# A change to a kernel

A Trainium2 kernel in raw Bass. Each change is traced through the code before it is run; then its result is given, and at the end why.

## The inputs

From the reference program:

~~~python
kernel_name = 'mk_adj_resnorm_d1_adj_r2_c05e53'
_drawn_inputs = setup_inputs
def setup_inputs(seed: int=0):
    np.random.seed(seed)
    _w = jnp.asarray
    def _rec_inputs():
        import jax
        import jax.numpy as jnp
        _gk = jax.random.key(seed)
        x = -0.0004039 + 1 * jax.random.normal(jax.random.fold_in(_gk, 1), (32, 256, 384), jnp.float32)
        _a = jax.random.bernoulli(jax.random.fold_in(_gk, 2), 0.03125, (32, 256, 256))
        _af = _a.astype(jnp.float32)
        adj = _af
        return (x, adj)
    x, adj = _rec_inputs()
    def _L0_gnn_setup():
        import jax, jax.numpy as jnp
        import numpy as np
        B, L, H = (8, 1024, 384)
        LN_EPS = 1e-12
        key = jax.random.key(seed)
        ks = jax.random.split(key, 10)
        hidden_state = jax.random.normal(ks[0], (B, L, H), dtype=jnp.float32)
        adjacency = jax.random.randint(ks[1], (B, L, L), 0, 2).astype(jnp.float32)
        bound = 1.0 / np.sqrt(H)
        W_left = jax.random.normal(ks[2], (H, H), dtype=jnp.float32) * np.sqrt(2.0 / (H + H))
        b_left = jax.random.uniform(ks[3], (H,), minval=-bound, maxval=bound, dtype=jnp.float32)
        W_self = jax.random.normal(ks[4], (H, H), dtype=jnp.float32) * np.sqrt(2.0 / (H + H))
        b_self = jax.random.uniform(ks[5], (H,), minval=-bound, maxval=bound, dtype=jnp.float32)
        W_right = jax.random.normal(ks[6], (H, H), dtype=jnp.float32) * np.sqrt(2.0 / (H + H))
        b_right = jax.random.uniform(ks[7], (H,), minval=-bound, maxval=bound, dtype=jnp.float32)
        gamma = jnp.ones((H,), dtype=jnp.float32)
        beta = jnp.zeros((H,), dtype=jnp.float32)
        return {'hidden_state': hidden_state, 'adjacency': adjacency, 'W_left': W_left, 'b_left': b_left, 'W_self': W_self, 'b_self': b_self, 'W_right': W_right, 'b_right': b_right, 'gamma': gamma, 'beta': beta}
    _L0_gnn_all = _L0_gnn_setup()
    _L0_gnn_in = {k: v for k, v in _L0_gnn_all.items() if k in ('W_left', 'b_left', 'W_self', 'b_self', 'W_right', 'b_right', 'gamma', 'beta')}
    del _L0_gnn_all
    return {'x': x, 'adj': adj, 'L0_gnn_W_left': _L0_gnn_in['W_left'], 'L0_gnn_b_left': _L0_gnn_in['b_left'], 'L0_gnn_W_self': _L0_gnn_in['W_self'], 'L0_gnn_b_self': _L0_gnn_in['b_self'], 'L0_gnn_W_right': _L0_gnn_in['W_right'], 'L0_gnn_b_right': _L0_gnn_in['b_right'], 'L0_gnn_gamma': _L0_gnn_in['gamma'], 'L0_gnn_beta': _L0_gnn_in['beta']}
def setup_inputs(seed=0):
    import zlib
    import numpy as np
    out = dict(_drawn_inputs(seed))
    spreads = {'L0_gnn_gamma': (1.0, 0.2), 'L0_gnn_beta': (0.0, 0.1)}
    factors = {'L0_gnn_b_self': 8.0}
    for name, (base, spread) in spreads.items():
        noise = np.random.default_rng([zlib.crc32(name.encode()), seed]).standard_normal(out[name].shape)
        drawn = base * np.exp(spread * noise) if base else spread * noise
        out[name] = jnp.asarray(drawn.astype(out[name].dtype))
    for name, factor in factors.items():
        out[name] = (out[name] * factor).astype(out[name].dtype)
    return out
~~~

## The kernel

This version passes the check below. Parts that the changes do not touch are left out, as marked.

~~~python
from contextlib import ExitStack
import concourse.bass as bass
from concourse import mybir
P = 128
UNROLL = 4
F32 = mybir.dt.float32
F32R = mybir.dt.float32r
ALU = mybir.AluOpType
ACT = mybir.ActivationFunctionType
AX = mybir.AxisListType.X
LN1_EPS = 1e-12
LN2_EPS = 1e-5
SUM_EPS = 1e-10
class Batch:
    def __init__(self, turn, u):
        self.turn, self.u = turn, u
        self.b = UNROLL * turn + u if isinstance(turn, int) else None
    def plus(self, d):
        return Batch(self.turn, self.u + d)
    def exists(self, batches):
        return self.b is None or 0 <= self.b < batches
    def n(self, per, c=0):
        return self.turn * (UNROLL * per) + (self.u * per + c)
    def slot(self, ring):
        return self.u % ring
    def loads(self, ring, c=0):
        return self.turn * (16 * UNROLL // ring) + 16 * (self.u // ring + c)
def every_batch(eng, batches, one):
    turns = batches // UNROLL
    for u in range(UNROLL):
        one(Batch(0, u))
    with eng.Fori(1, turns - 1) as turn:
        for u in range(UNROLL):
            one(Batch(turn, u))
    for u in range(UNROLL):
        one(Batch(turns - 1, u))
def gnn_resnorm(nc, x, x_t, adj, wt_left, b_left, wt_self, b_self, wt_right, b_right, gamma, beta, out):
    BATCHES, L, H = x.shape
    T = L // P
    C = H // P
    assert T == 2 and C == 3 and BATCHES % UNROLL == 0
    SCALE = 1.0 / float(H) ** 0.5
    LEFT, RIGHT, SELF = range(3)
    IN_FULL = 3
    BY_PE = 4
    WARM_UP = 6
    LARGEST = 3.0e38
    GROUPS = [(LEFT, 0), (LEFT, 1), (RIGHT, 0), (RIGHT, 1), (SELF, 0), (SELF, 1)]
    NG, NSPLIT, PBANKS = 6, 4, 4
    LAST_ORDER = [0, 1, 4, 2, 5, 3]
    VEC = 256
    BANK = 512
    R = 32
    Q = P // R
    FULL, MASK_LEFT, MASK_RIGHT = range(3)
    ATTEND = [
# ... lines 57 to 59 left out
    with ExitStack() as ctx:
        def sb(name, shape, dt=F32):
            return ctx.enter_context(nc.sbuf_tensor(name, shape, dt))
        def psum(name, shape):
            return ctx.enter_context(nc.psum_tensor(name, shape, F32))
        def sem(name):
            return ctx.enter_context(nc.semaphore(name))
        ident = sb("ident", [P, P])
        zeros = sb("zeros", [P, H], F32R)
        minus_half = sb("minus_half", [P, 2 * T])
# ... lines 70 to 72 left out
        bias = [sb(f"bias{w}", [P, H]) for w in range(3)]
# ... lines 74 to 92 left out
        dt_full = sb("dt_full", [P, 2, T * T, P], F32R)
        dt_left = sb("dt_left", [P, 2, T, P], F32R)
        dt_right = sb("dt_right", [P, 2, T, P], F32R)
        proj_hi = sb("proj_hi", [P, NSPLIT, H], F32R)
        proj_lo = sb("proj_lo", [P, NSPLIT, H], F32R)
        stats1 = sb("stats1", [P, T, 6])
        stats2 = sb("stats2", [P, T, 6])
        moments = sb("moments", [P, 2 * T, 2])
        sums = sb("sums", [P, T, T])
        denom = sb("denom", [P, T])
        eps = [sb(f"eps{i}", [P, 2 * T]) for i in range(2)]
        var_eps = sb("var_eps", [P, 2 * T])
        rstd = [sb(f"rstd{i}", [P, 2 * T]) for i in range(2)]
        shift = [sb(f"shift{i}", [P, 2 * T]) for i in range(2)]
        normed = sb("normed", [P, T, H])
        scaled = sb("scaled", [P, T, H])
        shifted = sb("shifted", [P, T, H])
        rows = sb("rows", [1, 2, H])
        rows_hi = sb("rows_hi", [1, 2, H], F32R)
        rows_lo = sb("rows_lo", [1, 2, H], F32R)
        ones_row = sb("ones_row", [1, P], F32R)
        ps_scores = psum("ps_scores", [P, T, BANK])
        ps_proj = [psum(f"ps_proj{i}", [P, BANK]) for i in range(PBANKS)]
        ps_ctx = psum("ps_ctx", [P, T, BANK])
        x_loaded = [sem(f"x_loaded{i}") for i in range(UNROLL)]
        xt_loaded = [sem(f"xt_loaded{i}") for i in range(UNROLL)]
        adj_loaded = [sem(f"adj_loaded{i}") for i in range(UNROLL)]
        first_xt_loaded = [sem(f"first_xt_loaded{c}") for c in range(C - 1)] + [xt_loaded[0]]
        left_loaded = [sem(f"left_loaded{c}") for c in range(C)]
        w_loaded = {RIGHT: sem("right_loaded"), SELF: sem("self_loaded")}
        rows_loaded = sem("rows_loaded")
        bias_loaded = [sem(f"bias_loaded{w}") for w in range(3)]
        ones_row_ready = sem("ones_row_ready")
        rows_hi_ready = sem("rows_hi_ready")
        rows_lo_ready = sem("rows_lo_ready")
        vectors_loaded = sem("vectors_loaded")
        stored = [sem(f"stored{i}") for i in range(2)]
        ident_zeroed = sem("ident_zeroed")
        ident_ready = sem("ident_ready")
        minus_half_ready = sem("minus_half_ready")
        zeros_ready = sem("zeros_ready")
        moments_ready = sem("moments_ready")
        w_hi_ready = sem("w_hi_ready")
# ... lines 136 to 160 left out
        diag_ready = sem("diag_ready")
        dt_lo_ready = sem("dt_lo_ready")
        proj_lo_ready = sem("proj_lo_ready")
        stats1_ready = sem("stats1_ready")
        moments1_ready = sem("moments1_ready")
        denom_ready = sem("denom_ready")
        eps_ready = sem("eps_ready")
        var_eps_ready = sem("var_eps_ready")
        shift_ready = sem("shift_ready")
        y_ready = sem("y_ready")
        stats2_ready = sem("stats2_ready")
        near_scaled_ready = sem("near_scaled_ready")
        near_shifted_ready = sem("near_shifted_ready")
        near_normed_ready = sem("near_normed_ready")
        near_var_ready = sem("near_var_ready")
        near_rstd_ready = sem("near_rstd_ready")
        last_moments_ready = sem("last_moments_ready")
        last_scaled_ready = sem("last_scaled_ready")
        last_shifted_ready = sem("last_shifted_ready")
        last_var_ready = sem("last_var_ready")
        last_rstd_ready = sem("last_rstd_ready")
        last_shift_ready = sem("last_shift_ready")
        last_centred_ready = sem("last_centred_ready")
        last_half_ready = sem("last_half_ready")
        moments2_ready = sem("moments2_ready")
        triangles_ready = sem("triangles_ready")
        rstd_ready = sem("rstd_ready")
        scaled_ready = [sem(f"scaled_ready{t}") for t in range(T)]
        shifted_ready = [sem(f"shifted_ready{t}") for t in range(T)]
        x_rows = x.rearrange("b (t p) h -> b p t h", p=P)
        xt_rows = x_t.rearrange("b (c p) l -> b p c l", p=P)
        adj_rows = adj.rearrange("b (t p) m -> b p t m", p=P)
        out_rows = out.rearrange("b (t p) h -> b p t h", p=P)
        def bank(at, g):
            assert UNROLL * NG % PBANKS == 0
            return (at.u * NG + g) % PBANKS
        dt_dram = nc.dram_tensor("dt_dram", [P, Q * T * T * R], F32, kind="Internal")
        cross_dram = nc.dram_tensor("cross_dram", [P, Q * T * T * R], F32, kind="Internal")
        dt_rows, cross_rows = (d.rearrange("(a c) (q e) -> q c a e", c=R, q=Q) for d in (dt_dram, cross_dram))
        def blocks(t):
            return ps_scores[:, t, 0:3 * P].rearrange("p (q k c) -> p q k c", q=Q, k=3)
        def exponentials(t):
            return ps_scores[:, t, 0:3 * P].rearrange("p (q e) -> p q e", q=Q)[:, :, R:3 * R]
        def last(at):
            return at.b == BATCHES - 1
        def order(at):
            return LAST_ORDER if last(at) else list(range(NG))
        block = ctx.enter_context(nc.Block())
        @block.sync
        def _(sp):
            def load(b, slot):
                sp.dma_start(x_sb[slot][:], x_rows[b]).then_inc(x_loaded[slot], 16)
                sp.dma_start(adj_sb[slot][:], adj_rows[b]).then_inc(adj_loaded[slot], 16)
            def load_xt(b, slot):
                sp.dma_start(xt_sb[slot][:], xt_rows[b]).then_inc(xt_loaded[slot], 16)
            def store_turned(at):
                sp.wait_ge(turned_ready, at.n(1, 0))
                sp.dma_start(dt_dram[:], turned[:]).then_inc(turned_stored, 16)
            def load_turned(at):
                sp.wait_ge(turned_stored, at.n(16, 0))
                for q in range(Q):
                    sp.dma_start(dt_raw[q * R:(q + 1) * R].rearrange("p a k r -> p a (k r)"), dt_rows[q]).then_inc(dt_loaded, 16)
            def store_cross(at):
                sp.wait_ge(cross_turned_ready, at.n(1, 1 - IN_FULL))
                sp.dma_start(cross_dram[:], cross_turned[:]).then_inc(cross_stored, 16)
            def load_cross(at):
                sp.wait_ge(cross_stored, at.n(16, 16 * (1 - IN_FULL)))
                for q in range(Q):
                    sp.dma_start(cross_raw[q * R:(q + 1) * R].rearrange("p a h e -> p a (h e)"), cross_rows[q]
                                 ).then_inc(cross_loaded, 16)
            w_rows = [wt.rearrange("(c p) e -> p c e", p=P) for wt in (wt_left, wt_right, wt_self)]
            def load_weight(w):
                sp.dma_start(w_raw[w][:], w_rows[w]).then_inc(w_loaded[w], 16)
            def load_bias(w):
                vector = (b_left, b_right, b_self)[w]
                sp.dma_start(bias[w][:, 0:H], vector.partition_broadcast(P)).then_inc(bias_loaded[w], 16)
            for c in range(C):
                sp.dma_start(xt_sb[0][:, c, :], xt_rows[0][:, c, :]).then_inc(first_xt_loaded[c], 16)
# ... lines 239 to 251 left out
            def store(at):
                sp.wait_ge(out_ready, at.n(T, T))
                sp.dma_start(out_rows[at.n(1)], out_sb[at.slot(2)][:]).then_inc(stored[at.slot(2)], 16)
            def one(at):
# ... lines 256 to 270 left out
                if ahead.exists(BATCHES):
                    if at.plus(-2).exists(BATCHES):
                        sp.wait_ge(y_ready, at.n(T, -T))
                    load(ahead.n(1), ahead.slot(UNROLL))
                if nxt.exists(BATCHES):
# ... lines 276 to 287 left out
            for t in range(T):
                sp.wait_ge(out_ready, final.n(T, t + 1))
                if t == T - 1:
                    sp.wait_ge(last_half_ready, 1)
                sp.dma_start(out_rows[BATCHES - 1][:, t, :], out_sb[final.slot(2)][:, t, :]).then_inc(stored[final.slot(2)], 16)
            for i in range(2):
                sp.wait_ge(stored[i], 16 * (BATCHES // 2 + (T - 1 if i == final.slot(2) else 0)))
        @block.tensor
        def _(pe):
            def xt(at, c, a, b):
                tile = xt_split[at.slot(UNROLL)]
                return tile[:, c, a:b], tile[:, c, L + a:L + b]
# ... lines 300 to 302 left out
                def products(c, pairs, clear):
                    for t in range(T):
                        stationary = xt(at, c, t * P, (t + 1) * P)
                        moving = [keys(m) for m in xt(at, c, 0, L)]
                        for i, j in pairs:
                            mm = nc.tensor.matmul(blocks(t)[:, :, 1:3, :], stationary[i], moving[j], start=clear,
                                                  stop=(c == C - 1 and j == 0 and i == 1), skip_group_check=True)
                    return mm
# ... lines 311 to 323 left out
            def first_turn(at):
                pe.wait_ge(delta_ready, T * T)
                pe.wait_ge(ident_ready, 1)
                for t in range(T):
                    for h in range(T):
                        k = T * t + h
                        mm = nc.tensor.transpose(ps_ctx[:, 1, k * P:(k + 1) * P], delta[:, t, h * P:(h + 1) * P], ident[:])
                mm.then_inc(first_dt_ready, 1)
            def open_bank(to):
                return nc.tensor.matmul(to, zeros[:, 0:P], zeros[:], start=True, stop=True)
            def open_context(at):
                pe.wait_ge(dt_lo_ready, 1)
                open_bank(ps_ctx[:, 1, 0:H]).then_inc(ctx_opened, 1)
            def keys(tile, n=T):
                return tile.rearrange("p (h q c) -> p q h c", q=Q, h=n)
# ... lines 339 to 351 left out
            def product(at, g, c, clear=False):
                w, t = GROUPS[g]
                hi, lo = xt(at, c, t * P, (t + 1) * P)
                for i, (stationary, moving) in enumerate(((hi, w_hi), (hi, w_lo), (lo, w_hi))):
                    mm = nc.tensor.matmul(ps_proj[bank(at, g)][:, 0:H], stationary, moving[w][:, c, :], start=(clear and i == 0), stop=True,
                                          skip_group_check=True)
                return mm
# ... lines 359 to 371 left out
            def project_both(at, w):
                for c in range(C):
                    pe.wait_ge(w_lo_ready[w], c + 1)
                    for t in range(T):
                        product(at, GROUPS.index((w, t)), c, c == 0)
                pe.wait_ge(rows_lo_ready, 1)
                for t in range(T):
                    for row in (rows_hi, rows_lo):
                        mm = nc.tensor.matmul(ps_proj[bank(at, GROUPS.index((w, t)))][:, 0:H], ones_row[:], row[:, w, :], start=False,
                                              stop=True, skip_group_check=True)
                    mm.then_inc(proj_ready, 1)
# ... lines 383 to 433 left out
        def _(act):
            def split_xt(at):
                act.wait_ge(xt_loaded[at.slot(UNROLL)], at.loads(UNROLL, 1))
                nc.scalar.activation(xt_split[at.slot(UNROLL)][:, :, 0:L], xt_sb[at.slot(UNROLL)][:], ACT.Copy).then_inc(xt_hi_ready, 1)
            def split_first_xt():
                for c in range(C):
                    act.wait_ge(first_xt_loaded[c], 16)
                    nc.scalar.activation(xt_split[0][:, c, 0:L], xt_sb[0][:, c, :], ACT.Copy).then_inc(xt_hi_ready, 1)
            def split_weight(w, c):
                if w == LEFT:
                    act.wait_ge(left_loaded[c], 16)
                elif c == 0:
                    act.wait_ge(w_loaded[w], 16)
                nc.scalar.activation(w_hi[w][:, c, :], w_raw[w][:, c, :], ACT.Copy).then_inc(w_hi_ready, 1)
            def split_rows():
                act.wait_ge(rows_loaded, 32)
                nc.scalar.activation(rows_hi[:], rows[:], ACT.Copy).then_inc(rows_hi_ready, 1)
            def exps(at):
                act.wait_ge(neg_max_ready, at.n(T, T))
                for t in range(T):
                    nc.scalar.activation(exponentials(t), exponentials(t), ACT.Exp,
                                         bias=neg_max[:, t:t + 1], scale=-1.0,
                                         accum_out=z_sum[at.slot(2)][:, t:t + 1]).then_inc(exp_ready, 1)
            def seed_proj(at, g):
                w, t = GROUPS[g]
                if at.b == (0 if w == SELF else 1) and t == 0:
                    act.wait_ge(bias_loaded[w], 16)
                if g >= PBANKS:
                    act.wait_ge(proj_lo_ready, at.n(NSPLIT, g - PBANKS + 1))
                elif g + 2 < NSPLIT:
                    act.wait_ge(proj_lo_ready, at.n(NSPLIT, g + 2 + 1 - NSPLIT))
                else:
                    act.wait_ge(ctx_seeded, at.n(T, g + 2 + 1 - NSPLIT - T))
                nc.scalar.activation(ps_proj[bank(at, g)][:, 0:H], bias[w][:], ACT.Copy).then_inc(proj_seeded, 1)
            def split_proj(at, g):
                act.wait_ge(proj_ready, at.n(NG, order(at).index(g) + 1))
                nc.scalar.activation(proj_hi[:, g, 0:H], ps_proj[bank(at, g)][:, 0:H], ACT.Copy).then_inc(proj_hi_ready, 1)
            def split_delta(at):
                if at.b == 0:
                    act.wait_ge(first_dt_ready, 1)
                    nc.scalar.activation(dt_full[:, 0, :, :].rearrange("p k e -> p (k e)"), ps_ctx[:, 1, :], ACT.Copy).then_inc(dt_hi_ready, 1)
                else:
                    act.wait_ge(dt_loaded, at.n(64, 0))
                    act.wait_ge(ctx_ready, at.n(T, 0))
                    nc.scalar.activation(dt_full[:, 0, :, :].rearrange("p k (a r) -> p k a r", a=Q),
                                         dt_raw[:].rearrange("p a k r -> p k a r"), ACT.Copy).then_inc(dt_hi_ready, 1)
            def seed_ctx(at, t):
                act.wait_ge(proj_ready, at.n(NG, order(at).index(NSPLIT + t) + 1))
                if t == 0:
                    act.wait_ge(diag_ready, at.n(T, T))
                if at.b == 0:
                    act.wait_ge(ctx_opened, t + 1)
                nc.scalar.activation(ps_ctx[:, t, 0:H], ps_proj[bank(at, NSPLIT + t)][:, 0:H], ACT.Copy,
                                     scale=diag[at.slot(2)][:, t:t + 1]).then_inc(ctx_seeded, 1)
            def normalise(at):
                act.wait_ge(shift_ready, at.n(1, 1))
                for t in range(T):
                    nc.scalar.activation(normed[:, t, :], ps_ctx[:, t, 0:H], ACT.Identity, bias=shift[at.slot(2)][:, t:t + 1],
                                         scale=rstd[at.slot(2)][:, t:t + 1]).then_inc(normed_ready, 1)
            def outputs(at):
                nxt = at.plus(1).slot(2)
                act.wait_ge(shift_ready, at.n(1, 2))
                if at.plus(-2).exists(BATCHES):
                    act.wait_ge(stored[at.slot(2)], at.loads(2, 0))
                for t in range(T):
                    nc.scalar.activation(out_sb[at.slot(2)][:, t, :], y_sb[at.slot(2)][:, t, :], ACT.Identity,
                                         bias=shift[nxt][:, T + t:T + t + 1], scale=rstd[nxt][:, T + t:T + t + 1]
                                         ).then_inc(out_ready, 1)
            first = Batch(0, 0)
            for w, vector in ((LEFT, b_left), (RIGHT, b_right)):
                act.dma_start(rows[:, w, :], vector.partition_broadcast(1)).then_inc(rows_loaded, 16)
            split_first_xt()
            for c in range(C):
# ... lines 507 to 528 left out
            def one(at):
# ... lines 530 to 533 left out
                if last(at):
# ... lines 535 to 537 left out
                    split_proj(at, 1)
                    act.wait_ge(shift_ready, before.n(1, 1))
                    nc.scalar.activation(normed[:, 1, :], ps_ctx[:, 1, 0:H], ACT.Identity, bias=shift[before.slot(2)][:, 1:2],
                                         scale=rstd[before.slot(2)][:, 1:2]).then_inc(near_normed_ready, 1)
                    seed_proj(at, 5)
                    act.wait_ge(near_scaled_ready, 1)
                    seed_ctx(at, 0)
                    split_proj(at, 2)
                    outputs(second)
                    act.wait_ge(near_normed_ready, 1)
                    seed_ctx(at, 1)
                    split_proj(at, 3)
                    return
                if at.b != 1:
                    split_delta(at)
                split_proj(at, 0)
                if at.b == 1:
                    normalise(before)
                    split_xt(ahead)
                    exps(nxt)
                    split_proj(at, 1)
                    seed_proj(at, 4)
                    split_delta(at)
                    split_proj(at, 2)
                    seed_proj(at, 5)
                else:
                    normalise(before)
                    split_proj(at, 1)
                    seed_proj(at, 4)
                    if nxt.exists(BATCHES):
                        exps(nxt)
                    split_proj(at, 2)
                    seed_proj(at, 5)
                split_proj(at, 3)
                seed_ctx(at, 0)
                if nxt.exists(BATCHES):
                    seed_proj(nxt, 0)
                    seed_proj(nxt, 1)
                if third.exists(BATCHES):
                    split_xt(third)
                seed_ctx(at, 1)
                if nxt.exists(BATCHES):
                    seed_proj(nxt, 2)
                if second.exists(BATCHES):
                    outputs(second)
                if nxt.exists(BATCHES):
                    seed_proj(nxt, 3)
            every_batch(act, BATCHES, one)
            end = Batch(BATCHES // UNROLL, 0)
            outputs(end.plus(-2))
            final = end.plus(-1)
            y, to = y_sb[final.slot(2)], out_sb[final.slot(2)]
            rs, sh = rstd[end.slot(2)], shift[end.slot(2)]
            act.wait_ge(stored[final.slot(2)], final.loads(2, 0))
            act.wait_ge(last_shift_ready, 1)
            nc.scalar.activation(to[:, 0, :], y[:, 0, :], ACT.Identity, bias=sh[:, T:T + 1], scale=rs[:, T:T + 1]).then_inc(out_ready, 1)
            act.wait_ge(last_centred_ready, 1)
            act.wait_ge(last_rstd_ready, 4)
            nc.scalar.activation(to[:, 1, VEC:H], shifted[:, 1, VEC:H], ACT.Copy, scale=rs[:, T + 1:T + 2]).then_inc(out_ready, 1)
        @block.vector
        def _(dve):
            def split_xt(at):
                dve.wait_ge(xt_hi_ready, at.n(1, C))
                tile = xt_split[at.slot(UNROLL)]
                nc.vector.tensor_tensor(tile[:, :, L:2 * L], xt_sb[at.slot(UNROLL)][:], tile[:, :, 0:L].bitcast(F32),
                                        ALU.subtract).then_inc(xt_lo_ready, 1)
            def turn_cross(at):
                dve.wait_ge(cross_ready, at.n(1, 1 - IN_FULL))
                if at.b != IN_FULL:
                    dve.wait_ge(cross_stored, at.n(16, -16 * IN_FULL))
                nc.vector.transpose(cross_turned[:].rearrange("p (q h t r) -> p t q h r", q=Q, t=T, r=R),
                                    ps_scores[:, :, 0:3 * P].rearrange("p t (q k c) -> p t q k c", q=Q, k=3)[:, :, :, 1:3, :]
                                    ).then_inc(cross_turned_ready, 1)
            def finish_scores(at):
                in_full = at.b is not None and at.b < IN_FULL
                if in_full:
                    dve.wait_ge(scores_ready, at.n(1, 1))
                    nc.vector.memset(gate[:], 0.0)
                else:
                    dve.wait_ge(cross_loaded, at.n(64, 64 * (1 - IN_FULL)))
                    own = cross_raw[:].rearrange("p a h (t r) -> p a (h t) r", t=T)[:, :, 0::T + 1, :].rearrange("p a t r -> p t a r")
                    square = ps_scores[:, :, 0:3 * P].rearrange("p t (q k c) -> p t q k c", q=Q, k=3)[:, :, :, 0, :]
                    nc.vector.tensor_tensor(own, own, square, ALU.add).then_inc(own_added, 1)
                    dve.wait_ge(own_added, at.n(1, 1 - IN_FULL))
                    nc.vector.memset(gate[:], 0.0)
                for t in range(T):
                    ps = exponentials(t)
                    other = cross_raw[:, :, t, :]
                    if in_full:
                        other = zeros[:, 0:L].bitcast(F32).rearrange("p (q e) -> p q e", q=Q)
                    nc.vector.tensor_tensor_reduce(ps, ps, other, -SCALE, LARGEST, ALU.add, ALU.min, neg_max[:, t:t + 1]
                                                   ).then_inc(neg_max_ready, 1)
            def deltas(at):
                dve.wait_ge(adj_loaded[at.slot(UNROLL)], at.loads(UNROLL, 1))
                dve.wait_ge(exp_ready, at.n(T, T))
                for t in range(T):
                    for h in range(T):
                        d, a = (tile[:, t, h * P:(h + 1) * P].rearrange("p (q c) -> p q c", q=Q) for tile in (delta, adj_sb[at.slot(UNROLL)]))
                        nc.vector.scalar_tensor_tensor(d, blocks(t)[:, :, 1 + h, :], 1.0, a, ALU.mult, ALU.mult,
                                                       accum_out=sums[:, t, h:h + 1]).then_inc(delta_ready, 1)
            def turn(at):
                dve.wait_ge(delta_ready, at.n(T * T, T * T))
                if at.b != 1:
                    dve.wait_ge(turned_stored, at.n(16, -16))
                nc.vector.transpose(turned[:].rearrange("p (q k r) -> p k q r", q=Q, k=T * T),
                                    delta[:].rearrange("p t (h q c) -> p (t h) q c", q=Q, c=R)).then_inc(turned_ready, 1)
            def diagonal(at):
                dve.wait_ge(delta_ready, at.n(T * T, T * T))
                nc.vector.scalar_tensor_tensor(denom[:], z_sum[at.slot(2)][:], SUM_EPS, sums[:, :, 0], ALU.mult, ALU.add
                                               ).then_inc(denom_ready, 1)
                one_diagonal(at, 0)
                dve.wait_ge(denom_ready, at.n(2, 1))
                nc.vector.tensor_tensor(denom[:], denom[:], sums[:, :, 1], ALU.add).then_inc(denom_ready, 1)
                one_diagonal(at, 1)
                dve.wait_ge(denom_ready, at.n(2, 2))
                nc.vector.scalar_tensor_tensor(eps[at.slot(2)][:, 0:T], denom[:], LN1_EPS, denom[:], ALU.mult, ALU.mult
                                               ).then_inc(eps_ready, 1)
            def one_diagonal(at, t):
                nc.vector.scalar_tensor_tensor(on_diag[:, t, :], delta[:, t, t * P:(t + 1) * P], 1.0, ident[:],
                                               ALU.mult, ALU.mult, accum_out=diag[at.slot(2)][:, t:t + 1]
                                               ).then_inc(diag_ready, 1)
            def split_proj(at, g):
                dve.wait_ge(proj_hi_ready, at.n(NSPLIT, g + 1))
                nc.vector.tensor_tensor(proj_lo[:, g, 0:H], ps_proj[bank(at, g)][:, 0:H],
                                        proj_hi[:, g, 0:H].bitcast(F32), ALU.subtract).then_inc(proj_lo_ready, 1)
            def split_delta(at):
                dve.wait_ge(dt_hi_ready, at.n(1, 1))
                if at.b == 0:
                    lo, hi = (dt_full[:, half, :, :].rearrange("p k e -> p (k e)") for half in (1, 0))
                    nc.vector.tensor_tensor(lo, ps_ctx[:, 1, :], hi.bitcast(F32), ALU.subtract).then_inc(dt_lo_ready, 1)
                    return
                lo, hi = (dt_full[:, half, :, :].rearrange("p k (a r) -> p k a r", a=Q) for half in (1, 0))
                nc.vector.tensor_tensor(lo, dt_raw[:].rearrange("p a k r -> p k a r"), hi.bitcast(F32),
                                        ALU.subtract).then_inc(dt_lo_ready, 1)
            def context_stats(at, t):
                dve.wait_ge(ctx_ready, at.n(T, t + 1))
                nc.vector.bn_stats(stats1[:, t, :], ps_ctx[:, t, 0:H]).then_inc(stats1_ready, 1)
            def norm_variances(at):
                dve.wait_ge(stats1_ready, at.n(T, T))
                nc.vector.memset(gate[:], 0.0)
                for t in range(T):
                    nc.vector.bn_aggr(moments[:, t, :], stats1[:, t, :]).then_inc(moments1_ready, 1)
            def norm_var_eps(at, moments1, moments2):
                dve.wait_ge(moments1_ready, moments1)
                if moments2 is not None:
                    dve.wait_ge(moments2_ready, moments2)
                dve.wait_ge(eps_ready, moments1_eps(at))
                nc.vector.tensor_tensor(var_eps[:], moments[:, :, 1], eps[at.slot(2)][:], ALU.add).then_inc(var_eps_ready, 1)
            def moments1_eps(at):
                return at.n(1, 1)
            def norm_shift(at):
                dve.wait_ge(rstd_ready, at.n(1, 1))
                nc.vector.scalar_tensor_tensor(shift[at.slot(2)][:], moments[:, :, 0], -1.0, rstd[at.slot(2)][:], ALU.mult, ALU.mult
                                               ).then_inc(shift_ready, 1)
            def residual(at, t):
                dve.wait_ge(shifted_ready[t], at.n(1, 1))
                if t == 0:
                    dve.wait_ge(x_loaded[at.slot(UNROLL)], at.loads(UNROLL, 1))
                nc.vector.scalar_tensor_tensor(y_sb[at.slot(2)][:, t, :], shifted[:, t, :], 0.0, x_sb[at.slot(UNROLL)][:, t, :],
                                               ALU.max, ALU.add).then_inc(y_ready, 1)
            def residual_stats(at, t):
                dve.wait_ge(y_ready, at.n(T, t + 1))
                nc.vector.bn_stats(stats2[:, t, :], y_sb[at.slot(2)][:, t, :]).then_inc(stats2_ready, 1)
            def residual_moments(at):
                for t in range(T):
                    nc.vector.bn_aggr(moments[:, T + t, :], stats2[:, t, :]).then_inc(moments2_ready, 1)
            def split_rows():
                dve.wait_ge(rows_hi_ready, 1)
                nc.vector.tensor_tensor(rows_lo[:], rows[:], rows_hi[:].bitcast(F32), ALU.subtract).then_inc(rows_lo_ready, 1)
            def split_weight(w, c):
                dve.wait_ge(w_hi_ready, C * w + c + 1)
                nc.vector.tensor_tensor(w_lo[w][:, c, :], w_raw[w][:, c, :], w_hi[w][:, c, :].bitcast(F32), ALU.subtract
                                        ).then_inc(w_lo_ready[w], 1)
            nc.vector.memset(zeros[:].bitcast(F32), 0.0).then_inc(zeros_ready, 1)
            nc.vector.memset(ones_row[:].bitcast(F32), 1.0).then_inc(ones_row_ready, 1)
            for i in range(2):
                nc.vector.memset(eps[i][:], LN2_EPS)
            nc.vector.memset(moments[:], 1.0).then_inc(moments_ready, 1)
            first = Batch(0, 0)
            for c in range(C):
# ... lines 718 to 727 left out
            deltas(first)
            split_xt(first.plus(1))
            split_proj(first, 0)
            split_weight(SELF, 0)
            dve.wait_ge(ident_ready, 1)
            diagonal(first)
            split_weight(SELF, 1)
            split_weight(SELF, 2)
            split_proj(first, 1)
            split_delta(first)
            finish_scores(first.plus(1))
            split_xt(first.plus(2))
            for g in range(2, NSPLIT):
                split_proj(first, g)
            deltas(first.plus(1))
            turn(first.plus(1))
            def centre(t, ready):
                nc.vector.scalar_tensor_tensor(scaled[:, t, :], ps_ctx[:, t, 0:H], moments[:, t, 0:1], gamma_sb[:],
                                               ALU.subtract, ALU.mult).then_inc(ready, 1)
            def scale(at, t, ready):
                nc.vector.scalar_tensor_tensor(shifted[:, t, :], scaled[:, t, :], rstd[at.slot(2)][:, t:t + 1], beta_sb[:],
                                               ALU.mult, ALU.add).then_inc(ready, 1)
            def add_x(at, t):
                nc.vector.scalar_tensor_tensor(y_sb[at.slot(2)][:, t, :], shifted[:, t, :], 0.0, x_sb[at.slot(UNROLL)][:, t, :],
                                               ALU.max, ALU.add).then_inc(y_ready, 1)
            def finish_near(before, at):
                norm_var_eps(before, before.n(T, T), before.plus(-1).n(T, T))
                centre(0, near_scaled_ready)
                split_proj(at, 0)
                norm_shift(before)
                split_delta(at)
                split_proj(at, 1)
                dve.wait_ge(x_loaded[before.slot(UNROLL)], before.loads(UNROLL, 1))
                dve.wait_ge(near_scaled_ready, 1)
                scale(before, 0, near_shifted_ready)
                dve.wait_ge(near_shifted_ready, 1)
                add_x(before, 0)
                residual_stats(before, 0)
                split_proj(at, 2)
                dve.wait_ge(shifted_ready[1], before.n(1, 1))
                add_x(before, 1)
                context_stats(at, 0)
            def one(at):
                before, second = at.plus(-1), at.plus(-2)
                nxt, ahead, third = at.plus(1), at.plus(2), at.plus(3)
                if at.b == 0:
                    context_stats(at, 0)
# ... lines 775 to 777 left out
                if last(at):
                    finish_near(before, at)
                    return
                norm_var_eps(before, before.n(T, T), second.n(T, T) if second.exists(BATCHES) else None)
                if at.b == 1:
                    diagonal(at)
                    norm_shift(before)
                    split_proj(at, 0)
                    finish_scores(nxt)
                    split_xt(ahead)
# ... lines 788 to 793 left out
                    residual_stats(before, 0)
                    split_proj(at, 3)
                    turn_cross(ahead)
                else:
                    split_delta(at)
                    norm_shift(before)
                    split_proj(at, 0)
                    if nxt.exists(BATCHES):
                        finish_scores(nxt)
                    split_proj(at, 1)
                    if nxt.exists(BATCHES):
                        deltas(nxt)
                        turn(nxt)
                    split_proj(at, 2)
                    split_proj(at, 3)
                    residual(before, 0)
                    residual_stats(before, 0)
                    if ahead.exists(BATCHES):
                        turn_cross(ahead)
                residual(before, 1)
                residual_stats(before, 1)
                if nxt.exists(BATCHES):
                    diagonal(nxt)
                if third.exists(BATCHES):
                    split_xt(third)
                dve.wait_ge(stats2_ready, before.n(T, T))
                context_stats(at, 0)
                residual_moments(before)
            every_batch(dve, BATCHES, one)
            end = Batch(BATCHES // UNROLL, 0)
            final, second = end.plus(-1), end.plus(-2)
            own, nxt = final.slot(2), end.slot(2)
            def last_variance(t):
                dve.wait_ge(stats1_ready, final.n(T, t + 1))
                nc.vector.bn_aggr(moments[:, t, :], stats1[:, t, :]).then_inc(last_moments_ready, 1)
                dve.wait_ge(last_moments_ready, t + 1)
            def last_add(t):
                dve.wait_ge(last_scaled_ready, t + 1)
                scale(final, t, last_shifted_ready)
                dve.wait_ge(last_shifted_ready, t + 1)
                add_x(final, t)
            def last_moments(t):
                dve.wait_ge(stats2_ready, final.n(T, t + 1))
                nc.vector.bn_aggr(moments[:, T + t, :], stats2[:, t, :]).then_inc(moments2_ready, 1)
                dve.wait_ge(moments2_ready, final.n(T, t + 1))
            def last_var_eps(k):
                nc.vector.tensor_tensor(var_eps[:, k:k + 1], moments[:, k, 1:2], eps[own][:, k:k + 1], ALU.add).then_inc(last_var_ready, 1)
            last_variance(0)
            last_var_eps(0)
            dve.wait_ge(vectors_loaded, 2 * 16)
            dve.wait_ge(near_shifted_ready, 1)
            centre(0, last_scaled_ready)
            near = second
            residual_stats(near, 1)
            dve.wait_ge(stats2_ready, near.n(T, T))
            residual_moments(near)
            dve.wait_ge(moments2_ready, near.n(T, T))
            nc.vector.tensor_tensor(var_eps[:, T:2 * T], moments[:, T:2 * T, 1], eps[own][:, T:2 * T], ALU.add).then_inc(near_var_ready, 1)
            dve.wait_ge(x_loaded[final.slot(UNROLL)], final.loads(UNROLL, 1))
            dve.wait_ge(out_ready, final.n(T, -T))
            dve.wait_ge(last_rstd_ready, 1)
            last_add(0)
            dve.wait_ge(near_rstd_ready, 1)
            nc.vector.scalar_tensor_tensor(shift[own][:, T:2 * T], moments[:, T:2 * T, 0], -1.0, rstd[own][:, T:2 * T],
                                           ALU.mult, ALU.mult).then_inc(shift_ready, 1)
            residual_stats(final, 0)
            split_proj(final, 3)
            last_moments(0)
            last_var_eps(T)
            context_stats(final, 1)
            last_variance(1)
            last_var_eps(1)
            centre(1, last_scaled_ready)
            dve.wait_ge(last_rstd_ready, 2)
            nc.vector.scalar_tensor_tensor(shift[nxt][:, T:T + 1], moments[:, T, 0:1], -1.0, rstd[nxt][:, T:T + 1],
                                           ALU.mult, ALU.mult).then_inc(last_shift_ready, 1)
            dve.wait_ge(last_rstd_ready, 3)
            last_add(1)
            residual_stats(final, 1)
            last_moments(1)
            last_var_eps(T + 1)
            nc.vector.tensor_scalar(shifted[:, 1, :], y_sb[own][:, 1, :], moments[:, T + 1, 0:1], None, ALU.subtract
                                    ).then_inc(last_centred_ready, 1)
            dve.wait_ge(stored[own], final.loads(2, 0))
            dve.wait_ge(last_rstd_ready, 4)
            dve.wait_ge(last_centred_ready, 1)
            nc.vector.tensor_scalar(out_sb[own][:, 1, 0:VEC], shifted[:, 1, 0:VEC], rstd[nxt][:, T + 1:T + 2], None, ALU.mult
                                    ).then_inc(last_half_ready, 1)
        @block.gpsimd
        def _(pool):
            nc.gpsimd.memset(ident[:], 0.0).then_inc(ident_zeroed, 1)
            nc.gpsimd.memset(minus_half[:], -0.5).then_inc(minus_half_ready, 1)
            pool.wait_ge(ident_zeroed, 1)
            nc.gpsimd.affine_select(out=ident[:], in_=ident[:], compare_op=ALU.not_equal, fill=1.0, base=0,
                                    pattern=[[-1, P]], channel_multiplier=1).then_inc(ident_ready, 1)
            pool.wait_ge(minus_half_ready, 1)
            def triangles(at):
                for t in range(T):
                    for to, sign in ((dt_left, 1), (dt_right, -1)):
                        nc.gpsimd.affine_select(out=to[:, :, t, :], in_=dt_full[:, :, (T + 1) * t, :].bitcast(F32), compare_op=ALU.is_gt,
                                                fill=0.0, base=0, pattern=[[0, 2], [-sign, P]], channel_multiplier=sign
                                                ).then_inc(triangles_ready, 1)
            def power(at):
                pool.wait_ge(var_eps_ready, at.n(1, 1))
                nc.gpsimd.tensor_tensor(rstd[at.slot(2)][:], var_eps[:], minus_half[:], ALU.pow).then_inc(rstd_ready, 1)
            def gamma_of(at, t):
                if at.b == 0 and t == 0:
                    pool.wait_ge(vectors_loaded, 2 * 16)
                pool.wait_ge(normed_ready, at.n(T, t + 1))
                nc.gpsimd.tensor_tensor(scaled[:, t, :], normed[:, t, :], gamma_sb[:], ALU.mult).then_inc(scaled_ready[t], 1)
            def beta_of(at, t):
                pool.wait_ge(scaled_ready[t], at.n(1, 1))
                nc.gpsimd.tensor_tensor(shifted[:, t, :], scaled[:, t, :], beta_sb[:], ALU.add).then_inc(shifted_ready[t], 1)
            def one(at):
                before = at.plus(-1)
                if before.exists(BATCHES):
                    power(before)
                if at.b == 1:
                    gamma_of(before, 0)
                    beta_of(before, 0)
                pool.wait_ge(dt_lo_ready, at.n(1, 1))
                if before.exists(BATCHES) and at.b != 1 and not last(at):
                    gamma_of(before, 0)
                triangles(at)
                if last(at):
                    pool.wait_ge(near_normed_ready, 1)
                    nc.gpsimd.tensor_tensor(scaled[:, 1, :], normed[:, 1, :], gamma_sb[:], ALU.mult).then_inc(scaled_ready[1], 1)
                    beta_of(before, 1)
                    return
                if before.exists(BATCHES):
                    if at.b != 1:
                        beta_of(before, 0)
                    gamma_of(before, 1)
                    beta_of(before, 1)
            every_batch(pool, BATCHES, one)
            end = Batch(BATCHES // UNROLL, 0)
            def one_power(to, k, n, ready):
                nc.gpsimd.tensor_tensor(to[:, k:k + n], var_eps[:, k:k + n], minus_half[:, k:k + n], ALU.pow).then_inc(ready, 1)
            own, nxt = rstd[end.plus(-1).slot(2)], rstd[end.slot(2)]
            pool.wait_ge(last_var_ready, 1)
            one_power(own, 0, 1, last_rstd_ready)
            pool.wait_ge(near_var_ready, 1)
            one_power(own, T, T, near_rstd_ready)
            pool.wait_ge(last_var_ready, 2)
            one_power(nxt, T, 1, last_rstd_ready)
            pool.wait_ge(last_var_ready, 3)
            one_power(own, 1, 1, last_rstd_ready)
            pool.wait_ge(last_var_ready, 4)
            one_power(nxt, T + 1, 1, last_rstd_ready)
_INS = ["x", "x_t", "adj", "L0_gnn_W_left", "L0_gnn_b_left", "L0_gnn_W_self", "L0_gnn_b_self", "L0_gnn_W_right",
        "L0_gnn_b_right", "L0_gnn_gamma", "L0_gnn_beta"]
def kernel(**inputs):
    import numpy as _np
    import concourse.bacc as _bacc
    from concourse import mybir as _mybir
    from concourse.bass_utils import run_bass_kernel_spmd as _run
    nc = _bacc.Bacc("TRN2", target_bir_lowering=False, num_devices=1)
    arrays, args = {}, []
    for name in _INS:
        a = _np.asarray(inputs["x" if name == "x_t" else name])
        a = _np.ascontiguousarray(a.swapaxes(-1, -2) if "_W_" in name or name == "x_t" else a)
        arrays[f"in_{name}"] = a
        args.append(nc.dram_tensor(f"in_{name}", a.shape, _mybir.dt.from_np(a.dtype), kind="ExternalInput").ap())
    shape = arrays["in_x"].shape
    out = nc.dram_tensor("out_dram", shape, _mybir.dt.float32, kind="ExternalOutput").ap()
    gnn_resnorm(nc, *args, out)
    r = _run(nc, [arrays], core_ids=[0])
    return r.results[0]["out_dram"]
~~~

## The check

Each version is built for the chip and then run in the instruction-level simulator with its race detector on. The run must end, and the outputs must be finite and agree with the reference within bounds. A version can fail by a data race, a semaphore race, a deadlock, NaN or inf, wrong values, a read of memory that it has not written, or a refusal by the build. The simulator fills memory that was never written with NaN and refuses most reads of bytes that still belong to an earlier tile. The race detector takes semaphore waits and drains, with what follows from them, as order. Queue order serves between TensorE's matmuls and transposes, except in the row-tile case below; on another engine it does not order a compute instruction's write after an earlier compute instruction's read, whatever the distance. It also counts as data races, when nothing orders them, two engines on one PSUM bank and 32-partition quadrant, reads included; two matmuls from different row tiles of one tiling mode into one bank and quadrant; and two Pool instructions in which different Q7 cores both read or both write the same 16 partitions, the cores being counted from each operand's start partition. A wait on an engine's compute instruction covers its earlier compute instructions. Most reads of SBUF or PSUM bytes last written under another tensor's name are refused, padding included.

## Change 1, to the kernel above

~~~diff
--- before.py
+++ after.py
@@ -111,6 +111,10 @@
         rows_hi = sb("rows_hi", [1, 2, H], F32R)
         rows_lo = sb("rows_lo", [1, 2, H], F32R)
         ones_row = sb("ones_row", [1, P], F32R)
+        y_sum = sb("y_sum", [P, 1])
+        minus_mean = sb("minus_mean", [P, 1])
+        squares = sb("squares", [P, 1])
+        squares_var = sb("squares_var", [P, 1])
         ps_scores = psum("ps_scores", [P, T, BANK])
         ps_proj = [psum(f"ps_proj{i}", [P, BANK]) for i in range(PBANKS)]
         ps_ctx = psum("ps_ctx", [P, T, BANK])
@@ -179,6 +183,9 @@
         last_shifted_ready = sem("last_shifted_ready")
         last_var_ready = sem("last_var_ready")
         last_rstd_ready = sem("last_rstd_ready")
+        minus_mean_ready = sem("minus_mean_ready")
+        squares_ready = sem("squares_ready")
+        squares_var_ready = sem("squares_var_ready")
         last_shift_ready = sem("last_shift_ready")
         last_centred_ready = sem("last_centred_ready")
         last_half_ready = sem("last_half_ready")
@@ -584,11 +591,21 @@
                     seed_proj(nxt, 3)
             every_batch(act, BATCHES, one)
             end = Batch(BATCHES // UNROLL, 0)
-            outputs(end.plus(-2))
-            final = end.plus(-1)
+            final, second = end.plus(-1), end.plus(-2)
             y, to = y_sb[final.slot(2)], out_sb[final.slot(2)]
             rs, sh = rstd[end.slot(2)], shift[end.slot(2)]
+            act.wait_ge(y_ready, final.n(T, 1))
+            nc.scalar.activation(minus_mean[:], y_sum[:], ACT.Copy, scale=-1.0 / H).then_inc(minus_mean_ready, 1)
+            act.wait_ge(scaled_ready[0], end.plus(-3).n(1, 1))
+            act.wait_ge(minus_mean_ready, 1)
+            nc.scalar.activation(normed[:, 0, :], y[:, 0, :], ACT.Square, bias=minus_mean[:], accum_out=squares[:]).then_inc(squares_ready, 1)
+            act.wait_ge(squares_ready, 1)
+            nc.scalar.activation(squares_var[:], squares[:], ACT.Identity, bias=eps[final.slot(2)][:, T:T + 1], scale=1.0 / H
+                                 ).then_inc(squares_var_ready, 1)
+            outputs(second)
             act.wait_ge(stored[final.slot(2)], final.loads(2, 0))
+            act.wait_ge(last_rstd_ready, 3)
+            nc.scalar.activation(sh[:, T:T + 1], minus_mean[:], ACT.Copy, scale=rs[:, T:T + 1]).then_inc(last_shift_ready, 1)
             act.wait_ge(last_shift_ready, 1)
             nc.scalar.activation(to[:, 0, :], y[:, 0, :], ACT.Identity, bias=sh[:, T:T + 1], scale=rs[:, T:T + 1]).then_inc(out_ready, 1)
             act.wait_ge(last_centred_ready, 1)
@@ -747,9 +764,9 @@
             def scale(at, t, ready):
                 nc.vector.scalar_tensor_tensor(shifted[:, t, :], scaled[:, t, :], rstd[at.slot(2)][:, t:t + 1], beta_sb[:],
                                                ALU.mult, ALU.add).then_inc(ready, 1)
-            def add_x(at, t):
+            def add_x(at, t, total=None):
                 nc.vector.scalar_tensor_tensor(y_sb[at.slot(2)][:, t, :], shifted[:, t, :], 0.0, x_sb[at.slot(UNROLL)][:, t, :],
-                                               ALU.max, ALU.add).then_inc(y_ready, 1)
+                                               ALU.max, ALU.add, accum_out=total).then_inc(y_ready, 1)
             def finish_near(before, at):
                 norm_var_eps(before, before.n(T, T), before.plus(-1).n(T, T))
                 centre(0, near_scaled_ready)
@@ -827,15 +844,15 @@
                 dve.wait_ge(stats1_ready, final.n(T, t + 1))
                 nc.vector.bn_aggr(moments[:, t, :], stats1[:, t, :]).then_inc(last_moments_ready, 1)
                 dve.wait_ge(last_moments_ready, t + 1)
-            def last_add(t):
+            def last_add(t, total=None):
                 dve.wait_ge(last_scaled_ready, t + 1)
                 scale(final, t, last_shifted_ready)
                 dve.wait_ge(last_shifted_ready, t + 1)
-                add_x(final, t)
-            def last_moments(t):
-                dve.wait_ge(stats2_ready, final.n(T, t + 1))
-                nc.vector.bn_aggr(moments[:, T + t, :], stats2[:, t, :]).then_inc(moments2_ready, 1)
-                dve.wait_ge(moments2_ready, final.n(T, t + 1))
+                add_x(final, t, total)
+            def last_moments():
+                dve.wait_ge(stats2_ready, final.n(T, 1))
+                nc.vector.bn_aggr(moments[:, T + 1, :], stats2[:, 1, :]).then_inc(moments2_ready, 1)
+                dve.wait_ge(moments2_ready, final.n(T, 1))
             def last_var_eps(k):
                 nc.vector.tensor_tensor(var_eps[:, k:k + 1], moments[:, k, 1:2], eps[own][:, k:k + 1], ALU.add).then_inc(last_var_ready, 1)
             last_variance(0)
@@ -852,25 +869,19 @@
             dve.wait_ge(x_loaded[final.slot(UNROLL)], final.loads(UNROLL, 1))
             dve.wait_ge(out_ready, final.n(T, -T))
             dve.wait_ge(last_rstd_ready, 1)
-            last_add(0)
+            last_add(0, y_sum[:])
+            split_proj(final, 3)
             dve.wait_ge(near_rstd_ready, 1)
             nc.vector.scalar_tensor_tensor(shift[own][:, T:2 * T], moments[:, T:2 * T, 0], -1.0, rstd[own][:, T:2 * T],
                                            ALU.mult, ALU.mult).then_inc(shift_ready, 1)
-            residual_stats(final, 0)
-            split_proj(final, 3)
-            last_moments(0)
-            last_var_eps(T)
             context_stats(final, 1)
             last_variance(1)
             last_var_eps(1)
             centre(1, last_scaled_ready)
             dve.wait_ge(last_rstd_ready, 2)
-            nc.vector.scalar_tensor_tensor(shift[nxt][:, T:T + 1], moments[:, T, 0:1], -1.0, rstd[nxt][:, T:T + 1],
-                                           ALU.mult, ALU.mult).then_inc(last_shift_ready, 1)
-            dve.wait_ge(last_rstd_ready, 3)
             last_add(1)
             residual_stats(final, 1)
-            last_moments(1)
+            last_moments()
             last_var_eps(T + 1)
             nc.vector.tensor_scalar(shifted[:, 1, :], y_sb[own][:, 1, :], moments[:, T + 1, 0:1], None, ALU.subtract
                                     ).then_inc(last_centred_ready, 1)
@@ -935,10 +946,10 @@
             pool.wait_ge(near_var_ready, 1)
             one_power(own, T, T, near_rstd_ready)
             pool.wait_ge(last_var_ready, 2)
-            one_power(nxt, T, 1, last_rstd_ready)
+            one_power(own, 1, 1, last_rstd_ready)
+            pool.wait_ge(squares_var_ready, 1)
+            nc.gpsimd.tensor_tensor(nxt[:, T:T + 1], squares_var[:], minus_half[:, 0:1], ALU.pow).then_inc(last_rstd_ready, 1)
             pool.wait_ge(last_var_ready, 3)
-            one_power(own, 1, 1, last_rstd_ready)
-            pool.wait_ge(last_var_ready, 4)
             one_power(nxt, T + 1, 1, last_rstd_ready)
 _INS = ["x", "x_t", "adj", "L0_gnn_W_left", "L0_gnn_b_left", "L0_gnn_W_self", "L0_gnn_b_self", "L0_gnn_W_right",
         "L0_gnn_b_right", "L0_gnn_gamma", "L0_gnn_beta"]
~~~

### Trace

1. The diff, in order.
- SBUF: `y_sum`, `minus_mean`, `squares`, `squares_var`, each `[P, 1]` F32.
- Semaphores: `minus_mean_ready`, `squares_ready`, `squares_var_ready`.
- ACT tail: mean, squares and variance of the final batch's tile 0 are made before `outputs(second)`; ACT then writes `sh[:, T:T + 1]`.
- `add_x` and `last_add` take `total`, passed as `accum_out`.
- `last_moments` serves only tile 1, with counts `final.n(T, 1)`.
- DVE tail: tile 0's statistics, moments, variance and shift go; `split_proj(final, 3)` moves up.
- Pool tail: `own[1]` becomes the second power; `squares_var` feeds the third; the `last_var_ready` thresholds become 1, 2, 3.

2. The numbers. BATCHES is 32, so `end = Batch(8, 0)`, final is batch 31 (slot 1), second is batch 30 (slot 0), `end.slot(2)` is 0. `final.n(T, c)` is 62 + c. Thus `rs`, `sh` are `rstd[0]`, `shift[0]`, and `own` is 1.

3. Does `act.wait_ge(y_ready, final.n(T, 1))` identify tile 0 of batch 31? The threshold is 63. Batches 0 to 30 add two each, which makes 62, batch 30's pair coming from `finish_near`. `last_add(0, y_sum[:])` makes 63. Only DVE increments `y_ready`. Both y and `y_sum` come from that one instruction, so they are written before ACT reads them.

4. Is the accumulated value a sum? `deltas` uses the same builder call with `accum_out=sums[...]` and `ALU.mult, ALU.mult`, and `diagonal` consumes it as a row sum. A product would be zero on a sparse adjacency, so the accumulator adds. Here the elements are max(shifted, 0) + x, exactly y. `minus_mean` is then -sum/384.

5. The Square. `normed[:, 0, :]` is its dump; who still reads it? `gamma_of(before, 0)` on Pool runs for batch 0 at `at.b == 1`, then for 1 to 29 under `at.b != 1 and not last(at)`. That gives 30 increments of `scaled_ready[0]`. The new wait is `end.plus(-3).n(1, 1)` = 32 - 3 + 1 = 30, the read for batch 29. Batch 30's tile 0 goes through `centre`, not `normed`. The earlier ACT write is ordered through `normed_ready` into that Pool read. The write is safe.

6. The values on ACT. `minus_mean_ready` 1 precedes the Square's bias read, `squares_ready` 1 precedes the read of `squares`. By the Trainium skill's ScalarE page, ACTIVATE is func(scale * in + bias), so Square gives (y - mean)^2 and the accumulator output sums along the free dimension. Identity then gives squares/H + eps. `eps[1][:, T:T + 1]` was set by the opening memset to `LN2_EPS`; `diagonal` writes only columns 0 to T - 1. That memset is earlier on DVE than the instruction behind `y_ready` 63. The variance divides by 384, as the reference layer normalisation does. Operands are SBUF F32 with `[P, 1]` pointers, legal for ACT.

7. Pool's third power writes `rstd[0][:, 2:3]`. Who reads those old bytes? `norm_shift(30)` on DVE reads all of `rstd[0]` before `y_ready` 63, which ACT awaited. `outputs` of batch 29 reads columns 2 and 3 on ACT, inside batch 31's `one`, before the Identity that increments `squares_var_ready`. Pool waits for that, and a wait on an engine's compute instruction covers its earlier compute instructions. Both readers are ordered. `tensor_tensor` on SBUF with equal `[P, 1]` shapes is legal on Pool; `minus_half` holds -0.5 in column 0.

8. Do the power counts still name the right values? DVE calls `last_var_eps(0)`, `(1)`, `(T + 1)`: 1, 2, 3. Pool returns own[0] at 1, own[1] at 2, nxt[T] at 3, nxt[T+1] at 4. DVE's `last_rstd_ready` 2 before `last_add(1)` now means own[1], which `scale(final, 1)` reads. ACT's 3 precedes `rs[:, T:T + 1]`. Threshold 4 still means nxt[T+1]. All increments come from Pool in sequence, matching each consumer.

9. ACT's write of `sh[:, T:T + 1]`. Does its own read in `outputs` of batch 29 stay unordered, since queue order does not serve for ACT? ACT waits `last_rstd_ready` 3, which Pool raises after `squares_var_ready`, itself after those reads; also ACT's `squares_ready` wait covers them. DVE's `norm_shift(30)` write of `shift[0]` precedes `y_ready` 63. `last_shift_ready` 1 then precedes the final read. Closed.

10. Removed DVE waits. `residual_stats(final, 1)` awaits `y_ready` 64 and makes `stats2_ready` 63: 62 after batch 30 plus one. `last_moments` awaits 63, then makes `moments2_ready` 63 from 62. Its write to `moments[:, 3, :]` follows the read by the shift instruction, because residual_stats(final, 1) is later on DVE and its increment is awaited. `stats2[:, 1, :]` was read by `residual_moments(near)`, covered by the kept `moments2_ready` wait. `var_eps[:, 3:4]` was read by the near power, covered by `near_rstd_ready`. `var_eps[:, 1:2]` was read by `power(30)`, covered by `rstd_ready` in `norm_shift`. `moments[:, 1, :]` was read by `norm_shift(30)`, before the awaited `near_shifted_ready`. The lost waits leave no bare overwrite.

11. Earlier own[1] write: does an old reader of `rstd[1][:, 1:2]` remain? `normalise` of batch 29 read it before the `normed_ready` that Pool's `gamma_of(29, 1)` awaited, and DVE's `norm_shift(29)` precedes `last_var_ready` 2. The move is covered.

12. `split_proj(final, 3)` moved up: it awaits `proj_hi_ready`, raised in batch 31's `one` after ACT's `split_proj(at, 3)`. ACT's new instructions come after that and touch SBUF only, so no new PSUM pairing on the bank arises on ACT.

13. Can the tail cycle? ACT's `y_ready` 63 needs DVE's `last_add(0)`, which needs `out_ready` 60 (batch 29, already issued by ACT) and Pool's first power. `outputs(second)` needs `shift_ready` 32, which DVE raises after the near power and `split_proj(final, 3)`; neither needs ACT's tail. Pool waits for squares only after own[1], so DVE's `last_add(1)` is independent of it. The fourth power needs only DVE and step 3. `out_ready` still goes 61, 62 for batch 30 and 63, 64 for the final tiles, as sync expects. No cycle appears.

14. Weighing. Left-out lines of `one` do not hold any added access. SBUF growth is four tiny tensors. No fault is met in the traced places. The riskiest access is the Square's dump into `normed[:, 0, :]`, closed by `act.wait_ge(scaled_ready[0], end.plus(-3).n(1, 1))`. The forecast is a pass, with small residual risk in builder details such as `accum_out=None`.

Verdict before the run: it passes the check (chance of passing: 88 in 100).

### Result

The version passed the check.

## Why change 1 passed

A near version failed with a data race:

~~~text
RaceCondition: Single-core race (core 0)
WRITE(var_eps) without proper synchronization with prior op READ(var_eps) which is Pool instruction #291, but this WRITE is only synchronized with Pool instructions through #290.
Prior Instruction I-3515 :  PL TensorTensor wait:S[near_var_ready]>=1 out=[dt.float32@rstd1_set+2:[[4, 128], [1, 2]]] in=[dt.float32@var_eps_set+2:[[4, 128], [1, 2]], dt.float32@minus_half_set+2:[[4, 128], [1, 2]]] op=AluOpType.pow  update:S[near_rstd_ready]++1
[cut]
~~~

From that version to this one:

~~~diff
--- before.py
+++ after.py
@@ -115,4 +115,5 @@
         minus_mean = sb("minus_mean", [P, 1])
         squares = sb("squares", [P, 1])
+        squares_var = sb("squares_var", [P, 1])
         ps_scores = psum("ps_scores", [P, T, BANK])
         ps_proj = [psum(f"ps_proj{i}", [P, BANK]) for i in range(PBANKS)]
@@ -600,5 +601,5 @@
             nc.scalar.activation(normed[:, 0, :], y[:, 0, :], ACT.Square, bias=minus_mean[:], accum_out=squares[:]).then_inc(squares_ready, 1)
             act.wait_ge(squares_ready, 1)
-            nc.scalar.activation(var_eps[:, T:T + 1], squares[:], ACT.Identity, bias=eps[final.slot(2)][:, T:T + 1], scale=1.0 / H
+            nc.scalar.activation(squares_var[:], squares[:], ACT.Identity, bias=eps[final.slot(2)][:, T:T + 1], scale=1.0 / H
                                  ).then_inc(squares_var_ready, 1)
             outputs(second)
@@ -948,5 +949,5 @@
             one_power(own, 1, 1, last_rstd_ready)
             pool.wait_ge(squares_var_ready, 1)
-            one_power(nxt, T, 1, last_rstd_ready)
+            nc.gpsimd.tensor_tensor(nxt[:, T:T + 1], squares_var[:], minus_half[:, 0:1], ALU.pow).then_inc(last_rstd_ready, 1)
             pool.wait_ge(last_var_ready, 3)
             one_power(nxt, T + 1, 1, last_rstd_ready)
~~~

The easiest place to break was the destination of ACT's early variance. The passing version writes it to a fresh tensor, `squares_var[:]`, whose only reader is Pool's power after `pool.wait_ge(squares_var_ready, 1)`. No older reader of those bytes exists.

The near version wrote `var_eps[:, T:T + 1]` instead. Pool's `one_power(own, T, T, near_rstd_ready)` reads columns 2 and 3 of `var_eps`; the message prints that read as `var_eps_set+2`, Pool instruction #291. Before its write ACT had waited on `y_ready` 63. That follows `last_add(0, y_sum[:])` and so `last_rstd_ready` 1, the power into `own[0]`, likely #290. DVE waits `near_rstd_ready` only after that `last_add`, so nothing carried the near power's completion to ACT. The message names the read and its instruction. The cut output does not print the write, but ACT's is the only write of `var_eps` in which the two versions differ, and without it the check passes, so it is the partner.

In the kernel before the change, DVE wrote the column with `last_var_eps(T)`, after `dve.wait_ge(near_rstd_ready, 1)`.

The deciding rule comes from the message and the check: a write must be ordered by waits after an earlier read on another engine. The three differing places supply the separate tensor, its write and its read. The near version on a chip was not run.

The trace in hindsight. The forecast was right. Steps 7 and 13 decide most of it: Pool reaches the squares power only through `squares_var_ready`, and that wait also covers ACT's older reads of `rstd[0]`. 

The trace named the dump into `normed[:, 0, :]` as the riskiest access. It never asked why the variance needed its own tensor, although step 10 used `near_rstd_ready` to protect column 3 of `var_eps`. The same question about column 2 leads to the near version's fault.

Step 14 says of the left-out lines of `one` that they hold no added access, which the complete diff bears out. The pass settles the stated doubt over `accum_out=None`.

To carry over. When a calculation moves to another engine and starts earlier, list the last readers of its destination and check that the new engine's own waits cover them; a wait the old engine made later does not carry over.
